# A change to a kernel

A Trainium2 kernel in raw Bass. Each change is traced through the code before it is run; then its result is given, and at the end why.

## The inputs

From the reference program:

~~~python
kernel_name = 'mk_seq_postln_d1_jaxref_r4_386a6e'
_drawn_inputs = setup_inputs
def setup_inputs(seed: int=0):
    np.random.seed(seed)
    _w = jnp.asarray
    def _L0_attn_setup():
        import jax, jax.numpy as jnp
        import numpy as np
        B, N, D = (2, 1024, 512)
        H, DH, W = (8, 128, 128)
        SCALE = 8.0
        def _l2norm(t):
            return t / jnp.maximum(jnp.linalg.norm(t, axis=-1, keepdims=True), 1e-12)
        key = jax.random.key(seed)
        ks = jax.random.split(key, 5)
        return {'x': jax.random.normal(ks[0], (B, N, D), jnp.float32), 'Wq': jax.random.normal(ks[1], (H * DH, D), jnp.float32) * 0.02, 'Wkv': jax.random.normal(ks[2], (2 * H * DH, D), jnp.float32) * 0.02, 'q_scale': jnp.ones((DH,), jnp.float32), 'k_scale': jnp.ones((DH,), jnp.float32), 'Wg': jax.random.normal(ks[3], (H, D), jnp.float32) * 0.02, 'bg': jnp.zeros((H,), jnp.float32), 'Wo': jax.random.normal(ks[4], (D, H * DH), jnp.float32) * 0.02}
    _L0_attn_in = _L0_attn_setup()
    def _L0_ffn_setup():
        import jax, jax.numpy as jnp
        import numpy as np
        B, S, DIM = (2, 512, 512)
        INTER = 256
        E = 8
        K = 2
        N_SHARED = 1
        ROUTE_SCALE = 1.0
        key = jax.random.key(seed)
        ks = jax.random.split(key, 8)
        s_in = 1.0 / np.sqrt(DIM)
        s_hid = 1.0 / np.sqrt(INTER)
        return {'x': jax.random.normal(ks[0], (B, S, DIM), dtype=jnp.float32), 'gate_w': jax.random.normal(ks[1], (E, DIM), dtype=jnp.float32) * s_in, 'w1': jax.random.normal(ks[2], (E, INTER, DIM), dtype=jnp.float32) * s_in, 'w2': jax.random.normal(ks[3], (E, DIM, INTER), dtype=jnp.float32) * s_hid, 'w3': jax.random.normal(ks[4], (E, INTER, DIM), dtype=jnp.float32) * s_in, 'ws1': jax.random.normal(ks[5], (N_SHARED * INTER, DIM), dtype=jnp.float32) * s_in, 'ws2': jax.random.normal(ks[6], (DIM, N_SHARED * INTER), dtype=jnp.float32) * s_hid, 'ws3': jax.random.normal(ks[7], (N_SHARED * INTER, DIM), dtype=jnp.float32) * s_in}
    _L0_ffn_in = _L0_ffn_setup()
    _d = {'L0_attn_x': _L0_attn_in['x'], 'L0_attn_Wq': _L0_attn_in['Wq'], 'L0_attn_Wkv': _L0_attn_in['Wkv'], 'L0_attn_q_scale': _L0_attn_in['q_scale'], 'L0_attn_k_scale': _L0_attn_in['k_scale'], 'L0_attn_Wg': _L0_attn_in['Wg'], 'L0_attn_bg': _L0_attn_in['bg'], 'L0_attn_Wo': _L0_attn_in['Wo'], 'L0_ffn_gate_w': _L0_ffn_in['gate_w'], 'L0_ffn_w1': _L0_ffn_in['w1'], 'L0_ffn_w2': _L0_ffn_in['w2'], 'L0_ffn_w3': _L0_ffn_in['w3'], 'L0_ffn_ws1': _L0_ffn_in['ws1'], 'L0_ffn_ws2': _L0_ffn_in['ws2'], 'L0_ffn_ws3': _L0_ffn_in['ws3']}
    _x0 = _d['L0_attn_x']
    _d['L0_attn_x'] = jax.random.normal(jax.random.fold_in(jax.random.key(seed), 1), (4, 1024, 512), dtype=_x0.dtype)
    del _x0
    return _d
def setup_inputs(seed=0):
    import zlib
    import numpy as np
    out = dict(_drawn_inputs(seed))
    spreads = {'L0_attn_q_scale': (1.0, 0.6), 'L0_attn_k_scale': (1.0, 0.6), 'L0_attn_bg': (0.0, 0.8)}
    factors = {'L0_attn_Wq': 2.705, 'L0_attn_Wg': 5.837}
    for name, (base, spread) in spreads.items():
        noise = np.random.default_rng([zlib.crc32(name.encode()), seed]).standard_normal(out[name].shape)
        drawn = base * np.exp(spread * noise) if base else spread * noise
        out[name] = jnp.asarray(drawn.astype(out[name].dtype))
    for name, factor in factors.items():
        out[name] = (out[name] * factor).astype(out[name].dtype)
    return out
~~~

## The kernel

This version passes the check below. Parts that the changes do not touch are left out, as marked.

~~~python
from contextlib import ExitStack
import concourse.bass as bass
from concourse import mybir
ALU = mybir.AluOpType
ACT = mybir.ActivationFunctionType
F32 = mybir.dt.float32
F32R = mybir.dt.float32r
BF16 = mybir.dt.bfloat16
U32 = mybir.dt.uint32
I32 = mybir.dt.int32
AX_X = mybir.AxisListType.X
P = 128
D = 512
# ... lines 14 to 16 left out
NT = T // P
BLOCKS = 8
E = 8
I = 256
IC = I // P
EPS = 1e-5
BIG = 1e38
GRP = 512
HPG = GRP // P
NX = (2 * T + E * (P - 1)) // P
# ... lines 27 to 31 left out
NQ = NX + NT
# ... lines 33 to 36 left out
def block_kernel(nc, x, xT, wqkvT, woT, wo, wgT, bg, qs, ks, gateT, w13T, w2T, out):
    x2_d = nc.dram_tensor("x2_d", [T, D], F32, kind="Internal").ap()
    slot_d = nc.dram_tensor("slot_d", [SLOTS, 2], F32, kind="Internal").ap()
    eo_d = nc.dram_tensor("eo_d", [2 * T + 4 * P, D], F32, kind="Internal").ap()
    zero_d = nc.dram_tensor("zero_d", [P, D], F32, kind="Internal").ap()
    with ExitStack() as ctx:
        def sem(name):
            return ctx.enter_context(nc.semaphore(name))
        def sbuf(stack, name, shape, dt=F32):
            return stack.enter_context(nc.sbuf_tensor(name, shape, dt))
        bank = [ctx.enter_context(nc.psum_tensor(f"bank{i}", [P, GRP], F32)) for i in range(8)]
        psA, psS, psT, psO, psY = bank[0:2], bank[2:4], bank[4:6], bank[6], bank[7]
        ident = sbuf(ctx, "ident", [P, P])
        rstd = sbuf(ctx, "rstd", [P, 1])
        nhalf = sbuf(ctx, "nhalf", [P, HPG])
        bn6 = sbuf(ctx, "bn6", [P, 6])
# ... lines 53 to 136 left out
        ga = sbuf(s3, "ga", [P, 4, 2, D])
        gb = sbuf(s3, "gb", [P, 4, 2, D])
        oo = sbuf(s3, "oo", [P, 2, 2, D])
        mv2 = sbuf(s3, "mv2", [P, 2, 2, 2])
        rs2 = sbuf(s3, "rs2", [P, 2, 2])
# ... lines 142 to 256 left out
        w13_in = [sem(f"w13_in{i}") for i in range(E)]
        f_hi = sem("f_hi")
        f_lo = sem("f_lo")
        sh_lo = sem("sh_lo")
        sh2_in = sem("sh2_in")
        sh2_hi = sem("sh2_hi")
        sh2_lo = sem("sh2_lo")
        w2_in = [sem(f"w2_in{i}") for i in range(2)]
        w2_hi = sem("w2_hi")
        w2_lo = sem("w2_lo")
        gt_lo = sem("gt_lo")
        bx_in = [sem(f"bx_in{i}") for i in range(5)]
        bxg_in = [sem(f"bxg_in{i}") for i in range(4)]
        idxc_s = sem("idxc_s")
        dstc_s = sem("dstc_s")
        tx_s = sem("tx_s")
        bx_hi = sem("bx_hi")
        bx_lo = sem("bx_lo")
        h_s = sem("h_s")
        sil_s = sem("sil_s")
        g_s = sem("g_s")
        tg_s = sem("tg_s")
        gt_s = sem("gt_s")
        eo_s = sem("eo_s")
        res_s2 = sem("res_s2")
        wres_s = sem("wres_s")
        eo_out = [sem(f"eo_out{i}") for i in range(4)]
        exo_out = [sem(f"exo_out{i}") for i in range(4)]
        g_in = [sem(f"g_in{i}") for i in range(4)]
        zero_in = sem("zero_in")
        zero_out = sem("zero_out")
        gab_s = sem("gab_s")
        y_s = sem("y_s")
        fbn = sem("fbn")
        fmv = sem("fmv")
        fve = sem("fve")
        frs = sem("frs")
        fnm = sem("fnm")
        o_s = sem("o_s")
        o_out = [sem(f"o_out{i}") for i in range(2)]
        turns = {e.engine: sem(f"turns{n}") for n, e in enumerate((nc.sync, nc.gpsimd, nc.vector, nc.tensor))}
        block = ctx.enter_context(nc.Block())
        PROJ = ["q0", "k0", "q1", "k1", "v0", "v1", "v2"]
        QKV_COLS = {"q0": 0, "k0": H * P, "q1": GRP, "k1": H * P + GRP, "v0": 2 * H * P, "v1": 2 * H * P + GRP,
                    "v2": 2 * H * P + GRP + GRP // 2}
        QKV_WIDTH = {"v1": GRP // 2, "v2": GRP // 2 + H + E}
        PROJ_QK = ["q0", "k0", "q1", "k1"]
        W_LOADS = ["q0", "k0", "q1", "k1", "v0", "v1"]
        def projected(s, name):
            return 7 * s + PROJ.index(name) + 1
        NW = 8
        FIRST_BANK = {"q0": bank[0], "k0": bank[1], "q1": bank[2], "k1": bank[3], "v0": bank[4], "v1": bank[5], "v2": psY}
        def in_steps(eng, step):
            for s in range(3 * G):
                step(s, s % G, group=((s - 4) // G if s >= 4 else None))
            with eng.Fori(3, NG) as i:
                for j in range(G):
                    step(G * i + j, j, middle=True, group=i - 2)
        def routed(g, k):
            return 2 + RS * g + k
        def settled(eng):
            eng.sem_inc(turns[eng.engine], 1)
        def stages(s, middle):
            return (middle or s < NT), (middle or 1 <= s <= NT), (middle or s >= 2)
        def kind(q):
            return None if q < 0 or q >= NQ else "ex" if S1 <= q < S1 + NX else "sh"
        def row(q, q0):
            return q - S1 if kind(q0) == "ex" else q if q0 < S1 else q - NX
        def interior(q):
            return S1 + 4 <= q < S1 + NX - 4
        def taken(q, q0):
            return (res_s2 if kind(q0) == "sh" else wres_s), row(q, q0) + 1
        def stored(q, q0):
            return (eo_out if kind(q0) == "sh" else exo_out)[q0 % 4], 4 * (row(q, q0) - q0 % 4) + 16
        def result(q0):
            return eo[:, q0 % 4, :] if q0 % 4 < 2 else eo_b[:, q0 % 4 - 2, :]
        def place(q0):
            return (q0 + 2) % 4 if kind(q0) == "ex" else row(q0, q0) % 5
        def rows_of(q0):
            b = place(q0)
            return bx[:, b, :] if b < 4 else bx2[:, b - 4, :]
        def landed(q, q0):
            if kind(q0) == "ex":
                return bxg_in[place(q0)], 4 * (row(q, q0) - q0 % 4) + 16
            return bx_in[place(q0)], 16 * (row(q, q0) // 5 + 1)
        def place_free(q, q0):
            if kind(q0) == "ex" and q0 >= S1 + 4:
                return tx_s, q - 3
            before = max(p for p in range(q0) if place(p) == place(q0))
            return tx_s, before + 1
        def tile_steps(eng, step):
            for q in range(3, S1 + 8):
                step(q, q)
            with eng.Fori((S1 + 8) // 4, (S1 + NX - 4) // 4) as i:
                for k in range(4):
                    step(4 * i + k, S1 + 8 + k)
            for q in range(S1 + NX - 4, NQ + 1):
                step(q, q)
        PAIRS = NT // 2
        FIRST = S1 + NX
# ... lines 357 to 362 stand in the diff
        assert sorted(ORDER) == list(range(PAIRS))
        assert all(c < EARLY or at >= 2 * c + 2 - S1 for c, at in zip(ORDER, AT))
        AFTER = range(PAIRS, PAIRS + 2)
        def pair_at(q0):
            return AT.index(q0 - FIRST) if q0 - FIRST in AT else None
        def z_of(n):
            c = ORDER[n]
            return ga[:, n % 4, :, :] if c < EARLY else zs[:, 2 * c - S1:2 * c - S1 + 2, :]
        def lates(n):
            return sum(1 for c in ORDER[:n + 1] if c >= EARLY)
        @block.sync
        def _(sp):
            sp.dma_start(xt[:, 0, :, :], xT[:, 0:P].rearrange("(c p) n -> p c n", p=P)).then_inc(xt_in[0], 16)
            for n in range(6):
                c0 = [0, H * P, GRP, H * P + GRP, 2 * H * P, 2 * H * P + GRP][n]
                sp.dma_start(stage[n], wqkvT[:, c0:c0 + GRP].rearrange("(c p) n -> p c n", p=P)).then_inc(w_in[n], 16)
                if n == 3:
                    sp.dma_start(wo_n[:, :, :], wo.rearrange("(c p) k -> p c k", p=P)).then_inc(wo_n_in, 16)
            def weights(e):
                src = w13T[e, :, :].rearrange("(c p) n -> p c n", p=P)
                sp.dma_start(w13_f[e][:, :, :], src).then_inc(w13_in[e], 16)
            def load(q, q0):
                sp.dma_start(rows_of(q0), x2_d[row(q, q0) * P:(row(q, q0) + 1) * P, :]).then_inc(bx_in[place(q0)], 16)
            def store_rows(w, par):
                sp.wait_ge(x2_s, w + 1)
                settled(sp)
                for dst in (x2_d, eo_d):
                    sp.dma_start(dst[bass.ds(w * P, P), :], xr[:, par, 0:D]).then_inc(x2_out[par], 16)
                sp.dma_start(eo_d[bass.ds(w * P + T, P), :], zero_d).then_inc(zero_out, 16)
            def step(s, j, middle=False, group=None):
# ... lines 393 to 427 left out
            for q in range(3):
                load(q, q)
            weights(0)
            sp.wait_ge(sim_s, 4 * NT)
            sp.dma_start(sh2_raw[:, :, :], w2T[E, :, :].rearrange("(c p) n -> p c n", p=P)).then_inc(sh2_in, 16)
            load(3, 3)
            store_rows(NT - 2, 0)
            weights(1)
            weights(2)
            weights(3)
            store_rows(NT - 1, 1)
            sp.wait_ge(wo_s, 2 * NT)
            load(4, 4)
            def load_second(q, q0):
                b = q0 % 2
                if q0 >= S1 + 2:
                    sp.wait_ge(w2_lo, row(q, q0) - 1)
                    settled(sp)
                e = nc.values_load(expert_of[0:1, bass.ds(row(q, q0), 1)], engines=[mybir.EngineType.SP], min_val=0,
                                   max_val=E - 1, skip_runtime_bounds_check_because="it is a count cut off at E - 1")
                sp.dma_start(w2_raw[:, b, :, :],
                             w2T[bass.ds(e, 1), :, :].rearrange("a (c p) n -> p (a c) n", p=P)).then_inc(w2_in[b], 16)
            def load_pair(n):
                b, c = n % 4, ORDER[n]
                if n >= 4:
                    sp.wait_ge(o_s, 2 * (n - 4) + 2)
                for dst, src in ((ga, eo_d), (gb, eo_d[T:2 * T, :])):
                    sp.dma_start(dst[:, b, :, :],
                                 src[c * 2 * P:(c + 1) * 2 * P, :].rearrange("(t p) n -> p t n", p=P))\
                      .then_inc(g_in[b], 16)
            def store_pair(n):
                c = ORDER[n]
                for k in range(2):
                    sp.wait_ge(o_s, 2 * n + k + 1)
                    sp.dma_start(out[(2 * c + k) * P:(2 * c + k + 1) * P, :], oo[:, n % 2, k, :]).then_inc(o_out[n % 2], 16)
            def combine(n):
                if 2 <= n:
                    store_pair(n - 2)
                if n + 2 < PAIRS:
                    load_pair(n + 2)
            def step(q, q0):
                par = q0 % 2
                if q0 + 1 == S1:
                    sp.wait_ge(experts_s, 1)
                if kind(q0 + 1) == "ex":
                    load_second(q + 1, q0 + 1)
                for k in ((5, 6) if q0 == 3 else (q0 + 3,)):
                    if kind(k) == "sh":
                        sp.wait_ge(*place_free(k, k))
                        load(k, k)
                if 3 <= q0 < E - 1:
                    weights(q0 + 1)
                if q0 == FIRST + 2:
                    for i in range(4):
                        sp.wait_ge(exo_out[i], 16 * NX // 4)
                    sp.wait_ge(h_s, FIRST)
                    load_pair(0)
                    load_pair(1)
                if pair_at(q0) is not None:
                    combine(pair_at(q0))
            tile_steps(sp, step)
            for n in AFTER:
                combine(n)
            for q in o_out:
                sp.wait_ge(q, 16 * NT // 2)
        @block.gpsimd
        def _(pool):
            def split_x(s, par, first=False):
# ... lines 496 to 501 left out
                pool.tensor_tensor(xl[:, par, :, :], xt[:, par, :, :], xh[:, par, :, :].bitcast(F32), ALU.subtract)\
# ... lines 503 to 508 left out
            pool.memset(nhalf[:, :], -0.5).then_inc(consts, 1)
# ... lines 510 to 564 left out
            def next_ids(g):
                pool.wait_ge(scat, 32 * G * (g + 1))
                settled(pool)
                pool.tensor_scalar(rec[:, :, :, 0], rec[:, :, :, 0], float(G * P), None, ALU.add).then_inc(rec_id, 1)
            def power(n, first=False):
# ... lines 570 to 572 left out
                pool.tensor_tensor(rnorm[:, :], ssmax[:, :], nhalf[:, :], ALU.pow).then_inc(rn_s, 1)
            def normalise(u, g):
                pool.wait_ge(gs_s, 2 * u + g + 1)
                pool.wait_ge(exp_s, 2 * u + g + 1)
                pool.tensor_tensor(pp[:, g * HPG:(g + 1) * HPG, :], pp[:, g * HPG:(g + 1) * HPG, :],
                                   gs[:, g * HPG:(g + 1) * HPG].unsqueeze(2).to_broadcast([P, HPG, 2 * P]),
                                   ALU.mult).then_inc(pn_s, 1)
            def row_power(w):
                pool.wait_ge(ve_s, w + 1)
                pool.tensor_tensor(rstd[:, :], vareps[:, :], nhalf[:, 0:1], ALU.pow).then_inc(rstd_s, 1)
# ... lines 583 to 607 left out
            pool.tensor_tensor(sh13l[:, :, :], sh_raw[:, :, :], sh13h[:, :, :].bitcast(F32), ALU.subtract).then_inc(sh_lo, 1)
# ... lines 609 to 618 left out
                pool.wait_ge(scat, 16 * NSC)
                pool.indirect_dma_start(out=slot_t[0:NX, :], out_offset=None, in_=slot_d.rearrange("(r c) a -> r (c a)", c=P),
                                        in_offset=bass.IndirectOffsetOnAxis(blk_u[0:NX, 0:1], 0)).then_inc(tok_in, 16)
            def gather(q, q0):
                b = place(q0)
                pool.wait_ge(*place_free(q, q0))
                settled(pool)
                pool.tensor_copy(idxc[:, b, :], idx_u[:, bass.ds(row(q, q0), 1)]).then_inc(idxc_s, 1)
                pool.wait_ge(idxc_s, row(q, q0) + 1)
                settled(pool)
                pool.indirect_dma_start(out=bx[:, b, :], out_offset=None, in_=x2_d,
                                        in_offset=bass.IndirectOffsetOnAxis(idxc[:, b, :], 0)).then_inc(bxg_in[b], 16)
            def scatter_results(q, q0):
                if q0 >= S1 + 4:
                    pool.wait_ge(*stored(q - 4, q0 - 4))
                    settled(pool)
                pool.tensor_copy(dstc[:, q0 % 4, :], dst_u[:, bass.ds(row(q, q0), 1)]).then_inc(dstc_s, 1)
                pool.wait_ge(*taken(q, q0))
                settled(pool)
                pool.wait_ge(dstc_s, row(q, q0) + 1)
                settled(pool)
                if q0 == S1:
                    pool.wait_ge(zero_out, 16 * (NT + 4))
                    for i in eo_out:
                        pool.wait_ge(i, 16 * S1 // 4)
                pool.indirect_dma_start(out=eo_d, out_offset=bass.IndirectOffsetOnAxis(dstc[:, q0 % 4, :], 0),
                                        in_=result(q0), in_offset=None, compute_op=ALU.add).then_inc(exo_out[q0 % 4], 16)
            def z_store(k, k0):
                if k0 == 0:
                    for i in x2_out:
# ... lines 649 to 654 stand in the diff
                pool.tensor_tensor(ga[:, b, :, :], ga[:, b, :, :], gb[:, b, :, :], ALU.add).then_inc(gab_s, 1)
            def pair_power(n):
                b = n % 2
                pool.wait_ge(fmv, 2 * n + 2)
                if n >= 2:
                    pool.wait_ge(o_s, 2 * n - 2)
                pool.tensor_scalar(rs2[:, b, :], mv2[:, b, :, 1], EPS, None, ALU.add).then_inc(fve, 1)
                pool.tensor_scalar(nm2[:, b, :], mv2[:, b, :, 0], -1.0, None, ALU.mult).then_inc(fve, 1)
                pool.wait_ge(fve, 2 * n + 2)
                pool.tensor_tensor(rs2[:, b, :], rs2[:, b, :], nhalf[:, 0:2], ALU.pow).then_inc(frs, 1)
                pool.wait_ge(frs, n + 1)
                pool.tensor_tensor(nm2[:, b, :], nm2[:, b, :], rs2[:, b, :], ALU.mult).then_inc(fnm, 1)
            def step(q, q0):
                if kind(q0 + 3) == "ex":
                    if q0 + 3 == S1:
                        pool.wait_ge(idx_s, 1)
                        for i in x2_out:
                            pool.wait_ge(i, 32 * NT // 2)
                    gather(q + 3, q0 + 3)
                for k in ((0, 1) if q0 == 3 else (q0 - 2,)):
                    if k < S1:
                        z_store(k, k)
                if q0 == 6:
                    slot_table()
                if kind(q0 - 1) == "ex":
                    scatter_results(q - 1, q0 - 1)
                if q0 == FIRST + 2:
                    add_pair(0)
                if pair_at(q0) is not None:
# ... lines 684 to 690 stand in the diff
            act.dma_start(wgs[:, 0, :, :], wgT.rearrange("(c p) n -> p c n", p=P)).then_inc(wg_in, 16)
            act.dma_start(wgs[:, 1, :, :], gateT.rearrange("(c p) n -> p c n", p=P)).then_inc(wg_in, 16)
            act.dma_start(bgb[:, :], bg.partition_broadcast(P)).then_inc(small_in, 16)
            act.dma_start(qks[:, :], qs.rearrange("(p a) -> p a", a=1)).then_inc(small_in, 16)
            act.dma_start(ksc[:, :], ks.rearrange("(p a) -> p a", a=1)).then_inc(small_in, 16)
            def weight_high(n):
                if n < 6:
                    act.wait_ge(w_in[n], 16)
                    c0 = QKV_COLS[W_LOADS[n]]
                    act.activation(wh[:, :, c0:c0 + GRP], stage[n], ACT.Copy).then_inc(w_hi, 1)
                else:
                    c = slice((n - 6) * HPG, (n - 5) * HPG)
                    act.wait_ge(wo_in[n - 6], 16)
                    act.activation(woh[:, c, 0:D], wo_raw[:, c, 0:D], ACT.Copy).then_inc(w_hi, 1)
            weight_high(0)
            act.wait_ge(wg_in, 32)
            act.activation(wh[:, :, 3 * H * P:3 * H * P + H], wgs[:, 0, :, :], ACT.Copy)
            weight_high(1)
            weight_high(2)
            def weight_hi(e, chunks=slice(0, DC)):
                act.wait_ge(w13_in[e], 16)
                act.activation(w13h[:, e, chunks, :], w13_f[e][:, chunks, :], ACT.Copy).then_inc(f_hi, 1)
            def split_b(q, q0):
                par = q0 % 2
                act.wait_ge(tx_s, q + 1)
                if q0 >= 2:
                    act.wait_ge(h_s, q - 1)
                act.activation(bh[:, par, :, :], bank[par][:, :], ACT.Copy).then_inc(bx_hi, 1)
            def squares(s, j, n, first=False):
                act.wait_ge(proj, projected(s, PROJ_QK[j]))
# ... lines 721 to 824 left out
            def turned(q, q0):
                par = q0 % 2
                act.wait_ge(tg_s, q + 1)
                if q0 >= 2:
                    act.wait_ge(eo_s, q - 1)
                act.activation(gTh[:, par, :, :], bank[4 + par][:, 0:I], ACT.Copy).then_inc(gt_s, 1)
            def silu(q, q0):
# ... lines 832 to 835 left out
                act.activation(gg[:, par, :], bank[2 + par][:, 0:I], ACT.Silu).then_inc(sil_s, 1)
            def second_hi(q, q0):
                par = q0 % 2
                act.wait_ge(w2_in[par], 8 * (row(q, q0) - par) + 16)
                if q0 >= S1 + 2:
                    act.wait_ge(eo_s, q - 1)
                act.activation(w2h[:, par, :, :], w2_raw[:, par, :, :], ACT.Copy).then_inc(w2_hi, 1)
            def take_shared(q, q0):
                act.wait_ge(eo_s, q + 1)
# ... lines 845 to 847 left out
                act.activation(dst, bank[6 + q0 % 2][:, :], ACT.Copy).then_inc(res_s2, 1)
# ... lines 849 to 855 left out
            act.wait_ge(proj, 7 * NT)
            act.wait_ge(x_lo, NT + 1)
            act.activation(sh13h[:, :, :], sh_raw[:, :, :], ACT.Copy).then_inc(f_hi, 1)
            heads_T(u, 1, u % 2, True)
            route_exp(NG - 2)
            split_b(0, 0)
            exps(u, 0)
            split_b(1, 1)
            exps(u, 1)
            p_T(u, 0, False)
            o_high(u, 0, False)
            p_T(u, 1, False)
            o_high(u, 1, False)
            silu(0, 0)
            silu(1, 1)
            split_b(2, 2)
            shared_second()
            turned(0, 0)
            split_b(3, 3)
            turned(1, 1)
            silu(2, 2)
            route_exp(NG - 1)
            take_shared(0, 0)
            take_shared(1, 1)
            def normalise(n):
                act.wait_ge(fnm, n + 1)
                for k in range(2):
                    if n >= 2:
                        act.wait_ge(o_out[n % 2], 32 * (n // 2))
# ... lines 885 to 891 stand in the diff
                if q0 + 1 < NQ:
                    split_b(q + 1, q0 + 1)
                turned(q - 1, q0 - 1)
                if kind(q0) == "ex":
                    second_hi(q, q0)
                if 0 <= q0 - HIGH_AT < E:
                    weight_hi(q0 - HIGH_AT)
                if q0 < NQ:
                    silu(q, q0)
                if kind(q0 - 1) == "ex":
                    act.wait_ge(eo_s, q)
# ... lines 903 to 909 stand in the diff
            tile_steps(act, step)
            for n in AFTER:
                combine(n)
        @block.tensor
        def _(pe):
            def turn_tokens(q, q0):
                par = q0 % 2
                pe.wait_ge(*landed(q, q0))
                if q0 >= 2:
                    pe.wait_ge(bx_lo, q - 1)
                for c in range(DC):
                    mm = pe.transpose(bank[par][:, c * P:(c + 1) * P], rows_of(q0)[:, c * P:(c + 1) * P], ident[:, :])
                mm.then_inc(tx_s, 1)
            def expert_at(j):
                settled(pe)
                return nc.values_load(expert_of[0:1, bass.ds(j, 1)], engines=[mybir.EngineType.PE], min_val=0,
                                      max_val=E - 1, skip_runtime_bounds_check_because="it is a count cut off at E - 1")
            def hidden(q, q0, e=None, chunks=range(DC)):
                par = q0 % 2
                pe.wait_ge(bx_lo, q + 1)
                if q0 >= 2:
                    pe.wait_ge(g_s, q - 1)
                if q0 == 0:
                    pe.wait_ge(sh_lo, 1)
                if q0 == S1:
                    pe.wait_ge(f_lo, E)
                if kind(q0) == "ex":
                    hi, lo = (w[:, bass.ds(e, 1), :, :].rearrange("p a c n -> p (a c) n") for w in (w13h, w13l))
                else:
                    hi, lo = sh13h[:, :, :], sh13l[:, :, :]
                for c in chunks:
                    for k, (a, b) in enumerate(((bh, hi), (bh, lo), (bl, hi))):
                        mm = pe.matmul(bank[2 + par][:, :], a[:, par, c, :], b[:, c, :], start=(c == 0 and k == 0),
# ... lines 943 to 945 left out
            def turn_g(q, q0):
# ... lines 947 to 950 left out
                for m in range(IC):
                    mm = pe.transpose(bank[4 + par][:, m * P:(m + 1) * P], gg[:, par, m * P:(m + 1) * P], ident[:, :])
                mm.then_inc(tg_s, 1)
            def expert_out(q, q0):
# ... lines 955 to 960 left out
                if kind(q0) == "ex":
# ... lines 962 to 965 left out
                for m in range(IC):
                    for k, (a, b) in enumerate(((gTh, hi), (gTh, lo), (gTl, hi))):
                        mm = pe.matmul(bank[6 + par][:, :], a[:, par, m, :], b[:, m, :], start=(m == 0 and k == 0),
                                       stop=(m == IC - 1 and k == 2))
                mm.then_inc(eo_s, 1)
# ... lines 971 to 1175 left out
            def step(q, q0):
                if q0 == SLOT_Q:
# ... lines 1178 to 1180 left out
                    for n in range(2):
                        pe.transpose(bank[4 + q0 % 2][:, I + n * NX:I + (n + 1) * NX], rows[:, :, n], ident[0:NX, 0:NX])\
                          .then_inc(tok_turned, 1)
                if q0 + 1 < NQ:
# ... lines 1185 to 1187 left out
                e = expert_at(row(q, q0)) if kind(q0) == "ex" else None
                turn_g(q - 1, q0 - 1)
                if q0 < NQ:
                    hidden(q, q0, e)
                if q0 == 3:
                    pe.wait_ge(gt_lo, 2)
                    count_choices(NG - 1, bank[4 + q0 % 2][:, I:GRP])
# ... lines 1195 to 1197 left out
        def _(dve):
            dve.memset(vv[:, 1, :, :], 0.0).then_inc(kv_clear, 1)
            def weight_low(n):
# ... lines 1201 to 1206 left out
                dve.tensor_tensor(lo, raw, hi.bitcast(F32), ALU.subtract).then_inc(w_lo, 1)
            weight_low(0)
            dve.wait_ge(gate_sum, 1)
            dve.scalar_tensor_tensor(out=wgs[:, 1, :, :], in0=psO[:, 0:E].unsqueeze(1).to_broadcast([P, DC, E]),
                                     scalar=-1.0 / D, in1=wgs[:, 1, :, :], op0=ALU.mult, op1=ALU.add)\
# ... lines 1212 to 1215 left out
            dve.scalar_tensor_tensor(out=qks[:, :], in0=qks[:, :], scalar=-8.0, in1=ksc[:, :],
                                     op0=ALU.mult, op1=ALU.mult).then_inc(qks_s, 1)
            def weight_lo(e, half):
                c = slice(half * DC // 2, (half + 1) * DC // 2)
                dve.wait_ge(f_hi, e + 2)
                ins = dve.tensor_tensor(w13l[:, e, c, :], w13_f[e][:, c, :], w13h[:, e, c, :].bitcast(F32), ALU.subtract)
                if half == 1:
                    ins.then_inc(f_lo, 1)
            def split_b(q, q0):
                par = q0 % 2
                dve.wait_ge(bx_hi, q + 1)
                dve.tensor_tensor(bl[:, par, :, :].rearrange("p c n -> p (c n)"), bank[par][:, :],
                                  bh[:, par, :, :].rearrange("p c n -> p (c n)").bitcast(F32), ALU.subtract)\
                   .then_inc(bx_lo, 1)
            def sums(s, j, first=False):
# ... lines 1231 to 1234 left out
                dve.tensor_reduce(ssum[:, :], sq[:, :].rearrange("p (h d) -> p h d", d=P), AX_X, ALU.add)\
# ... lines 1236 to 1240 left out
            def scale(s, j, attn_on):
# ... lines 1242 to 1246 left out
                dve.tensor_tensor(qkn[:, j, :].rearrange("p (h d) -> p h d", d=P),
                                  b[:, :].rearrange("p (h d) -> p h d", d=P),
                                  rnorm[:, :].unsqueeze(2).to_broadcast([P, HPG, P]), ALU.mult).then_inc(scaled, 1)
            def heads_low(u, g, upar, first):
# ... lines 1251 to 1256 left out
                dve.scalar_tensor_tensor(out=qTl[:, heads, :].rearrange("p h d -> p (h d)"), in0=psT[0][:, :],
                                         scalar=qks[:, 0:1], in1=qTh[:, heads, :].rearrange("p h d -> p (h d)").bitcast(F32),
                                         op0=ALU.mult, op1=ALU.subtract).then_inc(trev, 1)
                dve.wait_ge(qk_hi, 4 * u + 2 * g + 2)
                dve.tensor_tensor(kTl[:, upar, heads, :].rearrange("p h d -> p (h d)"), psT[1][:, :],
                                  kTh[:, upar, heads, :].rearrange("p h d -> p (h d)").bitcast(F32), ALU.subtract)\
                   .then_inc(trev, 1)
            def mask_max(u, g, upar, first, banks=range(2)):
                for b in banks:
# ... lines 1266 to 1270 left out
                    for hh in range(2):
                        h = g * HPG + 2 * b + hh
                        dve.tensor_tensor_reduce(
                            pp[:, h, :], psS[b][:, hh * 2 * P:(hh + 1) * 2 * P],
                            mask[:, 1 - upar:3 - upar, :].rearrange("p k j -> p (k j)"), 1.0, 3e38, ALU.add, ALU.min,
                            neg_mx[:, h:h + 1]).then_inc(masked, 1)
            def gate_scale(u, g, first):
# ... lines 1278 to 1281 left out
                dve.scalar_tensor_tensor(out=gden[:, c], in0=ez[:, c], scalar=1.0, in1=esum[:, c],
                                         op0=ALU.add, op1=ALU.mult).then_inc(gden_s, 1)
# ... lines 1284 to 1287 left out
            def o_low(u, g):
                dve.wait_ge(o_hi, 2 * u + g + 1)
                dve.tensor_tensor(ol[:, g * HPG:(g + 1) * HPG, :].rearrange("p h d -> p (h d)"), psO[:, :],
                                  oh[:, g * HPG:(g + 1) * HPG, :].rearrange("p h d -> p (h d)").bitcast(F32),
                                  ALU.subtract).then_inc(o_lo, 1)
            def add_gate(s, par, first=False, early=False):
# ... lines 1294 to 1296 left out
                dve.tensor_tensor(zb[:, :], psY[:, GRP // 2:GRP // 2 + H], bgb[:, :], ALU.add)
# ... lines 1298 to 1300 left out
            def gate_low():
                dve.wait_ge(wg_split, 1)
                for n, cols in enumerate((slice(3 * H * P, 3 * H * P + H), slice(3 * H * P + H, NCOL))):
                    ins = dve.tensor_tensor(wl[:, :, cols], wgs[:, n, :, :], wh[:, :, cols].bitcast(F32), ALU.subtract)
# ... lines 1305 to 1320 left out
            def layernorm_stats(src, n, bn, m, v, prev):
                dve.bn_stats(bn6[:, :], src).then_inc(bn, 1)
                dve.wait_ge(bn, n + 1)
                settled(dve)
                dve.bn_aggr(mv[:, :], bn6[:, :]).then_inc(m, 1)
# ... lines 1326 to 1328 left out
                dve.tensor_scalar(vareps[:, :], mv[:, 1:2], EPS, None, ALU.add).then_inc(v, 1)
            def add_rows(w, par, half):
                if half == 0:
# ... lines 1332 to 1334 left out
                    dve.tensor_tensor(xr[:, par, D // 2:DG], psA[1][:, 0:DG - D // 2], xr[:, par, D // 2:DG], ALU.add)\
                       .then_inc(res_s, 1)
                else:
                    dve.wait_ge(wo_s, 2 * w + 2)
                    dve.tensor_tensor(xr[:, par, 0:D // 2], psY[:, 0:D // 2], xr[:, par, 0:D // 2], ALU.add)\
# ... lines 1340 to 1343 left out
            def finish_rows(w, par, t):
                dve.wait_ge(rstd_s, w + 1)
                dve.tensor_scalar(xr[:, par, :], xr[:, par, :], mv[:, 0:1], rstd[:, 0:1], ALU.subtract, ALU.mult)\
# ... lines 1347 to 1357 left out
            def route_shift(g, n):
                dve.wait_ge(lg_read, G * g + G)
                chained(dve.tensor_reduce(r_m[:, :], logits[:, :, :], AX_X, ALU.max), g - 1, n)
                chained(dve.tensor_tensor(shifted[:, :, :], logits[:, :, :], per_tile(r_m[:, :]), ALU.subtract), g - 1, n + 1)
            def route_choose(g, first=False, last=False):
# ... lines 1363 to 1368 left out
                chained(dve.tensor_reduce(r_m[:, :], scores_e[:, :, :], AX_X, ALU.add), g, 1)
                chained(dve.reciprocal(r_m[:, :], r_m[:, :]), g, 2)
                chained(dve.tensor_tensor(scores_e[:, :, :], scores_e[:, :, :], per_tile(r_m[:, :]), ALU.mult), g, 3)
                for k, (src, chosen) in enumerate(((scores_e, first_e), (left, second_e))):
# ... lines 1373 to 1375 left out
                    chained(dve.tensor_tensor(work[:, :, :], work[:, :, :], per_expert(rev[:, :]), ALU.mult), g, n + 2)
# ... lines 1377 to 1379 left out
                    if k == 0:
                        chained(dve.scalar_tensor_tensor(out=left[:, :, :], in0=chosen[:, :, :], scalar=-2.0,
                                                         in1=scores_e[:, :, :], op0=ALU.mult, op1=ALU.add), g, 9)
                chained(dve.tensor_tensor(both_e[:, :, :], first_e[:, :, :], second_e[:, :, :], ALU.add), g, 15)
            def route_rank(g, count, n):
                dve.wait_ge(counts, n)
                chained(dve.tensor_tensor(rank[:, :, :], count[:, 0:G * E].rearrange("p (t e) -> p t e", e=E),
                                          per_expert(carry[:, :]), ALU.add), g, 16)
                chained(dve.tensor_tensor(carry[:, :], count[:, G * E:G * E + E], carry[:, :], ALU.add), g, 17)
            def route_slots(g, n=20, dst=slot_u):
                for k, chosen in enumerate((first_e, second_e)):
                    chained(dve.tensor_tensor(work[:, :, :], rank[:, :, :], chosen[:, :, :], ALU.mult), g, n + 2 * k)
                    chained(dve.tensor_reduce(slot_w4[:, k, :], work[:, :, :], AX_X, ALU.add), g, n + 1 + 2 * k)
                chained(dve.tensor_copy(dst[:, :, :], slot_w4[:, :, :]), g, n + 4)
            def step(s, j, middle=False, group=None):
# ... lines 1395 to 1433 left out
                if u_first:
                    dve.wait_ge(wog_hi, 1)
                    dve.tensor_tensor(wol[:, :, D:DG], psO[:, 0:H * E].rearrange("p (h e) -> p h e", e=E),
                                      woh[:, :, D:DG].bitcast(F32), ALU.subtract).then_inc(wog_lo, 1)
# ... lines 1438 to 1450 left out
            def set_mask(s, i, first=False):
                if not first:
                    dve.wait_ge(masked, 8 * (s - 1))
                dve.tensor_scalar(mask[:, 2, :], mask[:, 0, :], flag[:, bass.ds(i, 1)], None, ALU.add)\
# ... lines 1455 to 1457 left out
            def gate_hidden(q, q0):
                par = q0 % 2
                dve.wait_ge(sil_s, q + 1)
                dve.tensor_tensor(gg[:, par, :], bank[2 + par][:, I:2 * I], gg[:, par, :], ALU.mult).then_inc(g_s, 1)
            def turned_low(q, q0):
# ... lines 1463 to 1466 left out
                if q0 >= 2:
                    dve.wait_ge(eo_s, q - 1)
                dve.tensor_tensor(gTl[:, par, :, :].rearrange("p c n -> p (c n)"), bank[4 + par][:, 0:I],
                                  gTh[:, par, :, :].rearrange("p c n -> p (c n)").bitcast(F32), ALU.subtract)\
                   .then_inc(gt_lo, 1)
            def second_low(q, q0):
                par = q0 % 2
                dve.wait_ge(w2_hi, row(q, q0) + 1)
                dve.tensor_tensor(w2l[:, par, :, :], w2_raw[:, par, :, :], w2h[:, par, :, :].bitcast(F32), ALU.subtract)\
# ... lines 1476 to 1496 left out
            dve.tensor_tensor(sh2l[:, :, :], sh2_raw[:, :, :], sh2h[:, :, :].bitcast(F32), ALU.subtract).then_inc(sh2_lo, 1)
# ... lines 1498 to 1514 left out
            def place_blocks():
                dve.wait_ge(b_const, 4)
                then(dve.tensor_tensor(small[:, 0, :], carry[:, :], e_base[:, :], ALU.subtract))
                then(dve.tensor_scalar(small_i[:, 0, :], small[:, 0, :], float(P - 1), None, ALU.add))
                then(dve.tensor_scalar(small_i[:, 1, :], small_i[:, 0, :], 7, None, ALU.arith_shift_right))
                then(dve.tensor_copy(small[:, 1, :], small_i[:, 1, :]))
                then(dve.tensor_tensor_scan(small[:, 2, :], ones_e[:, :], small[:, 1, :], 0.0, ALU.mult, ALU.add))
                then(dve.tensor_scalar(small[:, 3, :], small[:, 1, :], -1.0, float(T // P), ALU.mult, ALU.add))
                then(dve.tensor_scalar(small[:, 4, :], small[:, 2, :], jp[:, 0:1], None, ALU.is_le))
                then(dve.tensor_tensor(small[:, 5, :], small[:, 4, :], small[:, 3, :], ALU.mult))
                then(dve.tensor_reduce(blk_f[:, 0:1], small[:, 5, :], AX_X, ALU.add))
                then(dve.tensor_tensor(blk_f[:, 1:2], blk_f[:, 0:1], jp[:, 0:1], ALU.add))
                dve.tensor_copy(blk_u[:, 0:1], blk_f[:, 1:2]).then_inc(blk_s, 1)
            def place_experts():
                then(dve.tensor_tensor(jx[:, :, :], jx[:, :, :], small[:, 2, :].unsqueeze(1).to_broadcast([P, NX, E]),
                                       ALU.is_ge))
                then(dve.tensor_reduce(slot_f[:, 0, :], jx[:, :, :], AX_X, ALU.add))
                dve.tensor_scalar(expert_of[:, :], slot_f[:, 0, :], float(E - 1), None, ALU.min).then_inc(experts_s, 1)
            def slot_contents():
                b = bank[4 + SLOT_Q % 2]
                dve.wait_ge(experts_s, 1)
                dve.wait_ge(tok_turned, 2)
                then(dve.tensor_copy(slot_f[:, 0, :], b[:, I:I + NX]))
                then(dve.tensor_copy(slot_w[:, :], b[:, I + NX:I + 2 * NX]))
                then(dve.scalar_tensor_tensor(out=slot_f[:, 1, :], in0=slot_f[:, 0, :], scalar=float(2 * T),
                                              in1=jp128[:, :], op0=ALU.is_ge, op1=ALU.mult))
                then(dve.tensor_tensor(slot_f[:, 1, :], slot_f[:, 0, :], slot_f[:, 1, :], ALU.add))
                then(dve.tensor_copy(dst_u[:, :], slot_f[:, 1, :]))
                then(dve.tensor_scalar(slot_f[:, 1, :], slot_f[:, 0, :], float(T), float(T), ALU.is_ge, ALU.mult))
                then(dve.tensor_tensor(slot_f[:, 0, :], slot_f[:, 0, :], slot_f[:, 1, :], ALU.subtract))
                dve.tensor_scalar(idx_u[:, :], slot_f[:, 0, :], float(T - 1), None, ALU.min).then_inc(idx_s, 1)
            def total(n):
                b = n % 2
                z = z_of(n)
                dve.wait_ge(gab_s, n + 1)
                if ORDER[n] >= EARLY:
                    dve.wait_ge(res_s2, 2 * ORDER[n] + 2)
                    dve.tensor_tensor(z, z, ga[:, n % 4, :, :], ALU.add).then_inc(y_s, 1)
                    dve.wait_ge(y_s, lates(n))
                if n >= 2:
                    dve.wait_ge(fnm, n - 1)
                for k in range(2):
                    m = 2 * n + k
                    if m > 0:
                        dve.wait_ge(fmv, m)
# ... lines 1560 to 1567 stand in the diff
                    slot_contents()
                if q0 + 1 < NQ:
                    split_b(q + 1, q0 + 1)
                turned_low(q - 1, q0 - 1)
                if 0 <= q0 - LOW_AT < E:
                    weight_lo(q0 - LOW_AT, 0)
                if q0 == 3:
                    route_rank(NG - 1, bank[4 + q0 % 2][:, I:], NG)
                    route_slots(NG - 1, 18, slot_last)
                if q0 < NQ:
                    gate_hidden(q, q0)
                if q0 == 4:
                    place_blocks()
                if q0 == 5:
                    place_experts()
                if 0 <= q0 - LOW_AT < E:
                    weight_lo(q0 - LOW_AT, 1)
                if kind(q0) == "ex":
# ... lines 1586 to 1591 stand in the diff
_INS = ["x", "xT", "wqkvT", "woT", "wo", "wgT", "bg", "qs", "ks", "gateT", "w13T", "w2T"]
def kernel(**inputs):
    import numpy as _np
    import concourse.bacc as _bacc
    from concourse import mybir as _mybir
    from concourse.bass_utils import run_bass_kernel_spmd as _run
    a = {k: _np.asarray(v) for k, v in inputs.items()}
    x = a["L0_attn_x"].reshape(T, D)
    w13 = _np.concatenate([_np.concatenate([a["L0_ffn_w1"], a["L0_ffn_w3"]], axis=1),
                           _np.concatenate([a["L0_ffn_ws1"], a["L0_ffn_ws3"]], axis=0)[None]], axis=0)
    w2 = _np.concatenate([a["L0_ffn_w2"], a["L0_ffn_ws2"][None]], axis=0)
    laid = {
        "x": x,
        "xT": _np.pad(x.T, ((0, 0), (0, P))),
        "wqkvT": _np.concatenate([a["L0_attn_Wq"], a["L0_attn_Wkv"]], axis=0).T,
        "woT": a["L0_attn_Wo"].T,
        "wo": a["L0_attn_Wo"],
        "wgT": a["L0_attn_Wg"].T,
        "bg": a["L0_attn_bg"],
        "qs": a["L0_attn_q_scale"],
        "ks": a["L0_attn_k_scale"],
        "gateT": a["L0_ffn_gate_w"].T,
        "w13T": w13.transpose(0, 2, 1),
        "w2T": w2.transpose(0, 2, 1),
    }
    nc = _bacc.Bacc("TRN2", target_bir_lowering=False, num_devices=1, dynamic_dma_scratch_size=4096)
    arrays, args = {}, []
    for name in _INS:
        arr = _np.ascontiguousarray(laid[name])
        arrays[f"in_{name}"] = arr
        args.append(nc.dram_tensor(f"in_{name}", arr.shape, _mybir.dt.from_np(arr.dtype), kind="ExternalInput").ap())
    out = nc.dram_tensor("out_0", (T, D), F32, kind="ExternalOutput").ap()
# ... lines 1624 to 1626 left out
~~~

## The check

Each version is built for the chip and then run in the instruction-level simulator with its race detector on. The run must end, and the outputs must be finite and agree with the reference within bounds. A version can fail by a data race, a semaphore race, a deadlock, NaN or inf, wrong values, a read of memory that it has not written, or a refusal by the build. The simulator fills memory that was never written with NaN and refuses most reads of bytes that still belong to an earlier tile.

## Change 1, to the kernel above

~~~diff
--- before.py
+++ after.py
@@ -357,6 +357,7 @@
         SLOT_Q = S1 - 3
         LOW_AT = 4
         HIGH_AT = 3
+        LAST = PAIRS - 1
         EARLY = S1 // 2
         ORDER = [6, 0, 7, 1, 8, 9, 2, 10, 3, 11, 4, 12, 5, 13, 14, 15]
         AT = [3, 4, 5, 6, 7, 8, 10, 11, 12, 13, 14, 15, 16, 17, 18, 20]
@@ -649,6 +650,10 @@
                         pool.wait_ge(i, 32 * NT // 2)
                 pool.wait_ge(*taken(k, k0))
                 pool.dma_start(eo_d[k * P:(k + 1) * P, :], result(k0), accum_op=ALU.add).then_inc(eo_out[k0 % 4], 16)
+            def tile_power(k):
+                r = rs2[:, LAST % 2, k:k + 1]
+                pool.wait_ge(fve, 2 * LAST + k + 1)
+                pool.tensor_tensor(r, r, nhalf[:, 0:1], ALU.pow).then_inc(frs, 1)
             def add_pair(n):
                 b = n % 4
                 pool.wait_ge(g_in[b], 32 * (n // 4) + 32)
@@ -684,7 +689,10 @@
                     n = pair_at(q0)
                     if n + 1 < PAIRS:
                         add_pair(n + 1)
-                    pair_power(n)
+                    if n < LAST:
+                        pair_power(n)
+                if q0 >= NQ - 1:
+                    tile_power(q0 - NQ + 1)
             tile_steps(pool, step)
         @block.scalar
         def _(act):
@@ -885,7 +893,7 @@
                     act.activation(oo[:, n % 2, k, :], z_of(n)[:, k, :], ACT.Identity, bias=nm2[:, n % 2, k:k + 1],
                                    scale=rs2[:, n % 2, k:k + 1]).then_inc(o_s, 1)
             def combine(n):
-                if 1 <= n <= PAIRS:
+                if 1 <= n <= LAST:
                     normalise(n - 1)
             def step(q, q0):
                 par = q0 % 2
@@ -903,7 +911,7 @@
                     act.wait_ge(*stored(q - 5, q0 - 5))
                     act.activation(result(q0 - 1), bank[6 + 1 - par][:, :], ACT.Copy,
                                    scale=slot_w[:, bass.ds(row(q - 1, q0 - 1), 1)]).then_inc(wres_s, 1)
-                if kind(q0 - 1) == "sh":
+                if kind(q0 - 1) == "sh" and q0 - 1 < NQ - 2:
                     take_shared(q - 1, q0 - 1)
                 if pair_at(q0) is not None:
                     combine(pair_at(q0))
@@ -1560,8 +1568,28 @@
                     dve.bn_stats(bn6[:, :], z[:, k, :]).then_inc(fbn, 1)
                     dve.wait_ge(fbn, m + 1)
                     dve.bn_aggr(mv2[:, b, k, :], bn6[:, :]).then_inc(fmv, 1)
+            def finish_tile(k):
+                z, b = z_of(LAST)[:, k, :], LAST % 2
+                dve.wait_ge(gab_s, LAST + 1)
+                dve.wait_ge(eo_s, NQ - 1 + k)
+                dve.tensor_tensor(z, bank[6 + (NQ + k) % 2][:, :], ga[:, LAST % 4, k, :], ALU.add).then_inc(y_s, 1)
+                dve.wait_ge(y_s, lates(LAST) + k)
+                if k == 0:
+                    dve.wait_ge(fnm, LAST)
+                m = 2 * LAST + k
+                dve.wait_ge(fmv, m)
+                dve.bn_stats(bn6[:, :], z).then_inc(fbn, 1)
+                dve.wait_ge(fbn, m + 1)
+                dve.bn_aggr(mv2[:, b, k, :], bn6[:, :]).then_inc(fmv, 1)
+                dve.wait_ge(fmv, m + 1)
+                dve.tensor_scalar(rs2[:, b, k:k + 1], mv2[:, b, k, 1:2], EPS, None, ALU.add).then_inc(fve, 1)
+                dve.wait_ge(frs, LAST + 1 + k)
+                if k == 0:
+                    dve.wait_ge(o_out[b], 32 * (LAST // 2))
+                dve.tensor_scalar(oo[:, b, k, :], z, mv2[:, b, k, 0:1], rs2[:, b, k:k + 1], ALU.subtract, ALU.mult)\
+                   .then_inc(o_s, 1)
             def combine(n):
-                if n < PAIRS:
+                if n < LAST:
                     total(n)
             def step(q, q0):
                 if q0 == SLOT_Q:
@@ -1586,6 +1614,8 @@
                     second_low(q, q0)
                 if pair_at(q0) is not None:
                     combine(pair_at(q0))
+                if q0 >= NQ - 1:
+                    finish_tile(q0 - NQ + 1)
             tile_steps(dve, step)
             for n in AFTER:
                 combine(n)
~~~

### Trace

1. The diff, in its order.
 - Constants: `LAST = PAIRS - 1`.
 - Pool: new `tile_power(k)`, which waits on `fve`, takes `rs2[:, LAST % 2, k:k+1]` to the power -0.5 and increments `frs`.
 - Pool step: `pair_power(n)` only for `n < LAST`; `tile_power` when `q0 >= NQ - 1`.
 - Scalar `combine`: `1 <= n <= LAST`, so `normalise(LAST)` goes.
 - Scalar step: `take_shared` is dropped for the last two tiles (`res_s2`, banks 6 and 7).
 - Vector: new `finish_tile(k)`, touching `zs`, banks 6 and 7, `ga`, `bn6`, `mv2`, `rs2`, `oo`, and `y_s`, `fbn`, `fmv`, `fve`, `o_s`.
 - Vector `combine`: `n < LAST`. Vector step: `finish_tile` at the last two steps.

2. Numbers. T = 4096, so NT = 32, PAIRS = 16, LAST = 15. S1 stands in left-out lines. The last entry of `AT`, 20, used with `FIRST = S1 + NX`, fits `NQ = FIRST + 20` and S1 = 12, and the assert on `AT` holds with equality for c = 14 (18) and c = 15 (20). Thus pair 14 is handled at q0 = NQ - 2 and pair 15 at q0 = NQ. The new calls run at NQ - 1 and NQ. The parity of NQ is even if the step loops are to join on multiples of 4.

3. Is the bank the right one, with data in it? Tile NQ - 2 lands in `bank[6 + (NQ - 2) % 2]`, the same as `6 + (NQ + 0) % 2`; tile NQ - 1 uses the other. `eo_s` reaches q + 1 for tile q, so the waits NQ - 1 and NQ match the tiles. Each bank gets no later expert output. The Vector instruction has one PSUM input and one SBUF input, which the Trainium skill's "PSUM — Partial Sum Buffer" page permits. This closes.

4. Can dropping `take_shared` starve a waiter? `total` needed `res_s2 >= 2 * ORDER[n] + 2`, which is 32 only for c = 15, and `total(15)` no longer runs. For c = 14 it needs 30, given by tiles up to NQ - 3, which are still taken. `z_store` uses only k < S1. Bank reuse in `expert_out` is in left-out lines, but the last output in each bank has no successor. Closed for the printed waits.

5. Power chain. `pair_power` for n = 0..14 leaves `fve` = 30, `frs` = 15, `fnm` = 15. `finish_tile(0)` brings `fve` to 31, `tile_power(0)` waits for 31 and makes `frs` 16, and Vector waits for `LAST + 1 + 0` = 16. For k = 1 the values are 32 and 17. Could the Vector increment of `fve` meet Pool's wait for 30? `dve.wait_ge(fnm, LAST)` puts it after `pair_power(14)` has finished. The second increment follows `frs` 16, after Pool's wait for 31. Clean.

6. Statistics and sums. `lates(15)` = 10, nine late pairs already counted, so `y_s` becomes 10 and then 11, as waited. `fmv` is 30 before the first `bn_stats`, then 31, then 32. `gab_s` 16 comes from `add_pair(15)`, issued by Pool at pair 14. `z` is `zs[:, 18, :]` and `zs[:, 19, :]`, written whole by the sum before being read.

7. `rs2[:, 1, :]` was last read by `normalise(13)`. Is the Vector write ordered after that read? `fnm` 15 carries only `o_s` 26 from Pool, which covers pair 12. But `normalise(13)` is issued by Scalar at q0 = NQ - 2, and `silu(NQ - 1)` follows it on that strict FIFO queue. `gate_hidden(NQ - 1)` has `dve.wait_ge(sil_s, q + 1)` before `finish_tile(0)`. That line closes the reuse.

8. `oo[:, 1, :, :]` reuse. The wait is `o_out[1] >= 32 * 7` = 224, and pairs 1, 3, ..., 13 give 7 x 32 = 224. The last comes from `store_pair(13)`, issued by sync at `combine(15)`, which needs only `o_s` 28 from Scalar. Sync has no later Vector dependence before it, so no cycle arises.

9. Now `o_s`, which has gained a second incrementing engine. Scalar still supplies 29 and 30 from `normalise(14)`, called from `combine(15)` at q0 = NQ. Vector supplies one increment from `finish_tile(0)` at q0 = NQ - 1. Sync's `store_pair(14)` runs in `combine(16)` and waits for `2 * 14 + 0 + 1` = 29, then 30; `store_pair(15)` waits for 31, then 32. Is Vector's first increment behind Scalar's two?

10. Every wait in `finish_tile(0)`, tested against that question: `gab_s` 16 (Pool sum), `eo_s` NQ - 1 (PE), `y_s`, `fbn`, `fmv` (Vector itself), `fnm` 15 (Pool after `pair_power(14)`, which precedes `normalise(14)`), `frs` 16 (Pool, which waits only on `fve`), and `o_out[1]` 224 (store of pair 13). None follows from `normalise(14)`. The latter sits behind `turned(NQ - 1)`, which waits for `tg_s` NQ from PE's step NQ. Nothing makes Vector wait for that before `finish_tile(0)`. No wait on `o_s` exists in the Vector code at all.

11. The bad order: `o_s` is 28; Vector increments to 29 for tile 0 of pair 15; sync passes `wait_ge(o_s, 29)` and stores `oo[:, 0, 0, :]`, which `normalise(14)` may not yet have written. Scalar's first increment could then satisfy 30 while `oo[:, 0, 1, :]` is unwritten. Scalar may usually be faster, since Vector's chain is long, but speed does not order the increments. Even `finish_tile(1)` is behind only `turned(NQ - 1)`, through the printed Scalar order, not behind `normalise(14)`. This is the failure.

12. The remaining place: final waits on `o_out`. Each queue still gets 16 stores of 16, total 256, equal to `16 * NT // 2`. No hang follows.

13. Weighing. Banks, counts, `fve`, `rs2` and `oo` reuse close. The `o_s` waits for 29 and 30 can be met by increments of either Scalar or Vector with nothing ordering them, on every schedule as a matter of structure. The stale read of `oo` is a consequence of the same gap and needs an unlucky timing. The forecast is a report of a semaphore race on `o_s`.

Verdict before the run: it fails with a semaphore race (chance of passing: 7 in 100).

### Result

The version failed with a semaphore race.

~~~text
SemaphoreRace: DVE (I-9089) increments semaphore 240:o_s from 30 to 31 and is not ordered after SP (I-586)'s wait for it >= 29, which can be met by Activation (I-2896) (incremented it to 29) and also by this update: on hardware the wait may pass after either.
~~~

## Trying a fix

Steps 9 to 11 found this fault: the message's DVE update of `o_s` from 30 to 31 is not ordered after SP's wait for 29, nor after Activation's increment to 29. The repair must put `finish_tile(0)`'s increment behind both increments of `normalise(14)`.

~~~diff
--- before.py
+++ after.py
@@ -1587,4 +1587,5 @@
                 if k == 0:
                     dve.wait_ge(o_out[b], 32 * (LAST // 2))
+                    dve.wait_ge(o_s, 2 * LAST)
                 dve.tensor_scalar(oo[:, b, k, :], z, mv2[:, b, k, 0:1], rs2[:, b, k:k + 1], ALU.subtract, ALU.mult)\
                    .then_inc(o_s, 1)
~~~

Waiting for `o_s` 30 puts both Vector increments after those that SP's waits for 29 and 30 count. The new risk is a cycle. `normalise(14)` needs `turned(NQ - 1)`, whose PE input needs `gate_hidden(NQ - 1)`, issued before `finish_tile(0)`; its `o_out[0]` count comes from pair 12. The left-out waits of `turn_g` likely need only earlier Vector work. The `fve`, `frs` and `rs2` orders hold, so a pass is likely. Chance of passing: 90 in 100.

The patched version passed the check.

The pass confirms the added order on `o_s` and shows no cycle; the patched version was not run on a chip. The patch cures the fault, but Vector's last two output writes now wait for `normalise(14)` and lose that overlap. "must put" is too strong: a semaphore of their own for Vector's increments, awaited by `store_pair(LAST)`, would also do. The forecast guessed at `turn_g`'s left-out waits.

## Why change 1 failed

The rule behind the message: for a wait for at least a count, an increment that the wait did not count, and by which it can also be met in place of one it counted, must be ordered after that wait, or after the increments it counted. Before the change, every printed `o_s` increment came from Scalar's in-order `normalise`.

A chip could give wrong output: the early store could send out pair 12's rows. The Trainium skill's architecture page says engines synchronise only through semaphores. That order was not run.

The trace in hindsight. Steps 9 to 11 decided it and hold. Recounted: 28 increments from pairs 0 to 13, `fve` 30, `frs` 15, `lates(15)` = 10, `o_out[1]` 7 x 32 = 224, final 256.

Step 2's S1 = 12 and the even NQ were inferred around left-out lines, and step 4's bank reuse also rested on them. The printed `NX` line alone gives 71, so an even NQ needs left-out lines that change `NX`. Step 11's link from `turned(NQ - 1)` to `finish_tile(1)` also runs through left-out waits, not through Scalar's order alone; the fault does not rest on it. Step 10's claim of no `o_s` wait in Vector code holds for the printed lines of the failing version. The patched version's pass leaves the `rs2`, `oo` and `fve` chains of steps 5, 7 and 8 unreported by the checker.

To carry over. When a second engine comes to increment a semaphore, as when work moves but keeps its old completion semaphore, check for each wait for at least a count that every increment it does not count, and by which it can also be met in place of one it counts, is ordered after it or after the increments that it counts. Ascending totals alone do not show which data is ready.
